# A change to a kernel

A Trainium2 kernel in Tile. Each change is traced through the code before it is run; then its result is given, and at the end why.

## The inputs

From the reference program:

~~~python
kernel_name = 'mk_gps_d1_gnn_r16_1fc262'
~~~

The reference program's inputs, by name, type and shape:

~~~text
x: float32 [3125, 256]
src: int32 [100000]
dst: int32 [100000]
L0_gnn_theta_w: float32 [256, 256]
L0_gnn_theta_b: float32 [256]
L0_gnn_phi_w: float32 [256, 256]
L0_gnn_phi_b: float32 [256]
L0_mix_w_qkv: float32 [1536, 256]
L0_mix_w_out: float32 [256, 512]
L0_mix_b_out: float32 [256]
L0_ffn_Wr: float32 [256, 8]
L0_ffn_br: float32 [8]
L0_ffn_ln_g: float32 [8, 256]
L0_ffn_ln_b: float32 [8, 256]
L0_ffn_W1: float32 [8, 256, 1024]
L0_ffn_b1: float32 [8, 1024]
L0_ffn_W2: float32 [8, 1024, 256]
L0_ffn_b2: float32 [8, 256]
~~~

## The kernel

This version passes the check below. Parts that the changes do not touch are left out, as marked.

~~~python
from contextlib import ExitStack
import concourse.bass as bass
import concourse.tile as tile
from concourse import mybir
from concourse._compat import with_exitstack
from concourse.masks import make_identity
F32 = mybir.dt.float32
BF16 = mybir.dt.bfloat16
I32 = mybir.dt.int32
I16 = mybir.dt.int16
U32 = mybir.dt.uint32
AF = mybir.ActivationFunctionType
OP = mybir.AluOpType
AX = mybir.AxisListType
PSUM = bass.MemoryType.PSUM
DRAM = bass.MemoryType.DRAM
P = 128
N = 3125
NT = 25
NP = NT * P
TAIL = N - (NT - 1) * P
D = 256
NE = 100000
T = 782
EP = P * T
HEADS, DH = 8, 64
INNER = HEADS * DH
E = 8
H = 1024
FC = H // P
DENSE = (5, 6, 7, 1, 0, 2, 3, 4)
SM = 4 + FC
EPS = 1e-5
NEG = -1.0e38
GROUPS = ((12, 25), (6, 12), (1, 6), (0, 1))
STEPS = (240, 161, 228, 126)
CAPS = (512, 256, 256)
G = len(GROUPS)
COL = [sum(STEPS[:g]) for g in range(G + 1)]
FIRST = 4
REST = T - COL[G]
W = 8
WN = 5
KEPT = 6
LAG, STORED, PER_MIX = 6, 4, 6
PER_TILE = (5, 7, 4)
TICK = 1.25
ROWS = 256
KEYS = 391
KR = EP // KEYS
DUMP = NP
MAGIC = 1597463007.0
@with_exitstack
def gps_layer(ctx: ExitStack, tc: tile.TileContext, x, src, dst, thetaT, phiT, gbias, wq, wkvT,
              woT, bout, wr, br, small, w12, b2, out):
    nc = tc.nc
    keep = ctx.enter_context(tc.tile_pool(name="keep", bufs=1))
    dram = ctx.enter_context(tc.tile_pool(name="dram", bufs=1, space=DRAM))
    clock = {"now": 0.0, "edges": 0, "tasks": 0, "pe": 0.0}
    def on_pe(us):
        clock["pe"] = max(clock["pe"], clock["now"]) + us / TICK
    def row_index(ap):
        return bass.IndirectOffsetOnAxis(ap=ap, axis=0)
    issued = []
    ahead = []
    def behind(now):
        for a in now:
            for b in ahead:
                tc.add_manual_dep(a.ins, b.ins.name, mybir.DependencyInfo(
                    mybir.DependencyClass.NoSync, mybir.DependencyReason.DATA), reason="issue order")
        ahead[:] = now
        issued.extend(now)
    moved = []
    def move(queue, to, of):
        now = queue.dma_start(to, of)
        if moved:
            tc.add_manual_dep(now.ins, moved[-1].ins.name, mybir.DependencyInfo(
                mybir.DependencyClass.NoSync, mybir.DependencyReason.DATA), reason="issue order")
        moved[:] = [now]
    def gather(to, table, index):
        got = nc.gpsimd.indirect_dma_start(out=to, out_offset=None, in_=table, in_offset=row_index(index))
        behind([got])
    def scatter(*rows):
        put = []
        for table, index, of in rows:
            put.append(nc.gpsimd.indirect_dma_start(out=table, out_offset=row_index(index), in_=of, in_offset=None))
            for b in put[:-1]:
                tc.declare_no_dep(put[-1].ins, b.ins, reason="distinct rows")
        behind(put)
    b_d = dram.tile([NP, D], F32, name="b_d")
    s_d = dram.tile([EP + 1, D], F32, name="s_d")
    xs_d = [dram.tile([E * cap + 2 * P * (GROUPS[g][1] - GROUPS[g][0]), D], F32, name=f"xs_d{g}")
            for g, cap in enumerate(CAPS)]
    ys_d = [dram.tile([E * cap + 1, D], F32, name=f"ys_d{g}") for g, cap in enumerate(CAPS)]
    ident = keep.tile([P, P], F32, name="ident")
    make_identity(nc, ident)
    win = ExitStack()
    wide = win.enter_context(tc.tile_pool(name="win", bufs=WN))
    mm = win.enter_context(tc.tile_pool(name="mm", bufs=2, space=PSUM))
    early = ExitStack()
    ea = early.enter_context(tc.tile_pool(name="early", bufs=1))
    apart = keep.tile([P, P], F32, name="apart")
    nc.gpsimd.iota(apart, pattern=[[1, P]], base=0, channel_multiplier=-1, allow_small_or_imprecise_dtypes=True)
    before = keep.tile([P, P], F32, name="before")
    nc.vector.tensor_scalar(before, apart, 0.0, None, op0=OP.is_gt)
    def to_next(pool, apart):
        one_more = pool.tile([P, P], F32, name="one_more")
        nc.vector.tensor_scalar(one_more, apart, -1.0, None, op0=OP.is_equal)
        wraps = pool.tile([P, P], F32, name="wraps")
        nc.vector.tensor_scalar(wraps, apart, float(P - 1), None, op0=OP.is_equal)
        return one_more, wraps
    following = to_next(ea, apart)
    one_less = ea.tile([P, P], F32, name="one_less")
    nc.vector.tensor_scalar(one_less, apart, 1.0, None, op0=OP.is_equal)
    wraps_b = ea.tile([P, P], F32, name="wraps_b")
    nc.vector.tensor_scalar(wraps_b, apart, float(1 - P), None, op0=OP.is_equal)
    ones = keep.tile([P, P], F32, name="ones")
    nc.vector.memset(ones, 1.0)
    count = keep.tile([P, E], F32, name="count")
    nc.gpsimd.iota(count, pattern=[[1, E]], base=0, channel_multiplier=0, allow_small_or_imprecise_dtypes=True)
    one_h = keep.tile([P, 1], BF16, name="one_h")
    nc.vector.memset(one_h, 1.0)
    node = keep.tile([P, NT], F32, name="node")
    nc.gpsimd.iota(node, pattern=[[P, NT]], base=0, channel_multiplier=1, allow_small_or_imprecise_dtypes=True)
    lane = node[:, 0:1]
    eps = keep.tile([P, 1], F32, name="eps")
    nc.vector.memset(eps, EPS)
    real = keep.tile([P, 1], F32, name="real")
    nc.vector.tensor_scalar(real, lane, float(TAIL), None, op0=OP.is_lt)
    dstI = ea.tile([P, T], I32, name="dstI")
    srcI = keep.tile([P, T], I32, name="srcI")
    cut = keep.tile([P, T], F32, name="cut")
    x_sb = keep.tile([P, NT, D], F32, name="x_sb")
    SPLIT = GROUPS[0][0]
    xn_lo = keep.tile([P, SPLIT, D], F32, name="xn_lo")
    xn_hi = keep.tile([P, NT - SPLIT, D], F32, name="xn_hi")
    def xn2(i):
        return xn_lo[:, i, :] if i < SPLIT else xn_hi[:, i - SPLIT, :]
    def xnT(i, c=None):
        rows = xn2(i).rearrange("p (c k) -> p c k", c=2)
        return rows if c is None else rows[:, c, :]
    end_i = keep.tile([P, NT], I32, name="end_i")
    to_node = keep.tile([P, G, NT], F32, name="to_node")
    through = keep.tile([P, G, P], BF16, name="through")
    am_w = keep.tile([P, 2, 2 * D], F32, name="am_w")
    bias = keep.tile([1, 2 * D], F32, name="bias")
    wr_sb = keep.tile([P, 2, E], F32, name="wr_sb")
    br_sb = keep.tile([1, E], F32, name="br_sb")
    b2_sb = keep.tile([E, D], F32, name="b2_sb")
    sm = keep.tile([P, SM, E], F32, name="sm")
    table = keep.tile([P, 1], F32, name="table")
    no_edge = keep.tile([P, FIRST, NT], F32, name="no_edge")
    bad = keep.tile([P, 2 * G - 1], F32, name="bad")
    share = keep.tile([P, 2, NT], F32, name="share")
    slot_i = keep.tile([P, 2, NT], I32, name="slot_i")
    from_i = keep.tile([P, 2, NT], I32, name="from_i")
    full = keep.tile([P, E], F32, name="full")
    nc.vector.memset(bad, 0.0)
    def rows_of(of, g):
        n = STEPS[g] if g < G else REST
        return of[P * COL[g]:P * (COL[g] + n)].rearrange("(p t) -> p t", t=n)
    x_rows = x[0:(NT - 1) * P].rearrange("(i p) d -> p i d", p=P)
    def load_x():
        nc.vector.memset(x_sb[:, NT - 1, :], 0.0)
        for i0 in range(0, NT - 1, 6):
            move(nc.sync, x_sb[:, i0:i0 + 6, :], x_rows[:, i0:i0 + 6, :])
        move(nc.sync, x_sb[0:TAIL, NT - 1, :], x[(NT - 1) * P:N])
    def moments(pool, of, n):
        st = pool.tile([P, nc.vector.BN_STATS_DIM], F32, name=f"st{n}")
        nc.vector.bn_stats(st, of)
        mv = pool.tile([P, nc.vector.BN_AGGR_DIM], F32, name=f"mv{n}")
        nc.vector.bn_aggr(mv, st)
        return mv[:, 0:1], mv[:, 1:2]
    def normalize(to, of, mean, rs):
        nc.vector.tensor_scalar(to, of, mean, rs, op0=OP.subtract, op1=OP.mult)
    def norm_stages(work, ps, i, wb=None, b_rows=None, held=None):
        mean, var = moments(work, x_sb[:, i, :], 0)
        rs = work.tile([P, 1], F32, name="rs")
        nc.scalar.activation(rs, var, AF.Sqrt, bias=eps)
        yield
        nc.vector.reciprocal(rs, rs)
        xn = work.tile([P, D], F32, name="xn")
        normalize(xn, x_sb[:, i, :], mean, rs)
        tr = ps.tile([P, 2, P], F32, name="tr")
# ... lines 185 to 189 left out
        if wb is not None:
            bp = ps.tile([P, D], F32, name="bp")
# ... lines 192 to 194 left out
            if i % 5 == 0:
                held["bt"] = work.tile([P, 5, D], F32, name="bt", bufs=2)
# ... lines 197 to 199 left out
    def skewed(pieces, stages):
        pieces = list(pieces)
        for k in range(len(pieces) + max(ago for _, ago in stages)):
            for stage, ago in stages:
                if 0 <= k - ago < len(pieces):
                    next(pieces[k - ago], None)
    def search(pool, work, ps, flat):
        table = flat.rearrange("(r t) -> r t", t=KEYS)
        ends = work.tile([P, 2], I32, name="ends")
# ... lines 209 to 211 left out
        ends_f = work.tile([P, 2], F32, name="ends_f")
        nc.vector.tensor_copy(ends_f, ends)
        row = work.tile([P, NP], I16, name="row")
        nc.gpsimd.iota(row, pattern=[[1, NP]], base=0, channel_multiplier=0)
        past_p = ps.tile([P, NT, 2], F32, name="past_p")
        for k in range(2):
            past = work.tile([P, NP], BF16, name="past")
# ... lines 219 to 221 left out
        run = pool.tile([P, NT], F32, name="run")
        nc.vector.tensor_reduce(run, past_p, AX.X, OP.add)
        keys = {}
        def fetch():
            run_i = pool.tile([P, NT], I32, name="run_i")
            nc.vector.tensor_copy(run_i, run)
            for i in reversed(range(NT)):
                keys[i] = pool.tile([P, KEYS], I32, name=f"keys{i}")
                gather(keys[i], table, run_i[:, i:i + 1])
        return run, keys, fetch
    def places(pool, ps, run, keys, bound, following):
        upto = pool.tile([P, NT + 1], F32, name="upto")
        nc.vector.memset(upto[:, NT:NT + 1], 0.0)
        for i in reversed(range(NT)):
            hit = pool.tile([P, KEYS], BF16, name="hit", bufs=2)
# ... lines 237 to 240 left out
        next_p = ps.tile([P, NT], F32, name="mm")
# ... lines 242 to 244 left out
        has = pool.tile([P, NT], F32, name="has")
        nc.vector.tensor_tensor(has, upto[:, 0:NT], next_p, OP.is_gt)
        nc.vector.tensor_tensor(has, has, upto[:, 0:NT], OP.mult)
        for (i0, i1), most in bound:
            nc.vector.scalar_tensor_tensor(end_i[:, i0:i1], has[:, i0:i1], float(most), has[:, i0:i1], op0=OP.is_le,
                                           op1=OP.mult)
    def borders(pool, ps, firsts, lasts, ok, following):
        n = len(firsts)
        fl = pool.tile([P, 2, n + 1], F32, name="fl")
# ... lines 254 to 258 left out
        next_p = ps.tile([P, n], F32, name="mm")
# ... lines 260 to 262 left out
        to = pool.tile([P, n], F32, name="to")
        nc.vector.tensor_tensor(to, fl[:, 1, 0:n], next_p, OP.not_equal)
        nc.vector.tensor_scalar(to, to, ok, None, op0=OP.mult)
        valid = pool.tile([P, n], F32, name="valid")
        nc.vector.tensor_scalar(valid, fl[:, 1, 0:n], 0.0, None, op0=OP.is_ge)
        nc.vector.tensor_tensor(to, to, valid, OP.mult)
        dump = pool.tile([P, 1], F32, name="dump")
# ... lines 270 to 275 left out
        new = pool.tile([P, P], F32, name="new")
        rows = pool.tile([P, 2, P], F32, name="rows")
        for g in range(n):
            rows_p = ps.tile([P, 2, P], F32, name="mm")
# ... lines 280 to 286 left out
            rows = pool.tile([P, 2, P], F32, name="rows")
# ... lines 288 to 292 left out
    def cuts(dstI, lo, hi):
        nc.vector.tensor_tensor(cut[:, lo + 1:hi], dstI[:, lo + 1:hi], dstI[:, lo:hi - 1], OP.not_equal)
        nc.vector.tensor_scalar(cut[:, lo + 1:hi], cut[:, lo + 1:hi], NEG, None, op0=OP.mult)
    def fold(g, j, t, last):
        if last is not None:
            nc.vector.scalar_tensor_tensor(g[:, j, :], last, cut[:, t:t + 1], g[:, j, :], op0=OP.add, op1=OP.max)
        return g[:, j, :]
    def carry(pool, ps, g, last, chain, carried):
        lt_p = ps.tile([P, 2, P], F32, name="mm")
        for c in range(2):
            nc.tensor.transpose(lt_p[:, c, :], last[:, c * P:(c + 1) * P], ident)
        on_pe(0.7)
        yield 3
        st = pool.tile([P, 2, P], F32, name="ct", bufs=2)
        for c in range(2):
            nc.vector.tensor_tensor_scan(st[:, c, :], through[:, g, :], lt_p[:, c, :],
                                         chain[0][:, c, P - 1:P] if chain else 0.0, op0=OP.add, op1=OP.max)
        chain[:] = [st]
        yield 2
        cr_p = ps.tile([P, D], F32, name="mm")
        for c in range(2):
            nc.tensor.transpose(cr_p[:, c * P:(c + 1) * P], st[:, c, :], ident)
        on_pe(0.7)
        yield 3
        cr = pool.tile([P, D + 1], F32, name=f"cr{g}", bufs=1)
        nc.vector.memset(cr[:, D:D + 1], 1.0)
        nc.vector.tensor_copy(cr[:, 0:D], cr_p)
        carried[g] = cr
    def last_rows(work, i, table):
        r1 = work.tile([P, D], F32, name="r1", bufs=4)
        gather(r1, table, end_i[:, i:i + 1])
        return r1
    def without_edges(ps, i):
        am = ps.tile([P, 2 * D], F32, name="mm")
        nc.tensor.matmul(am, ones[0:1, :], bias, start=True, stop=False)
        for c in range(2):
            nc.tensor.matmul(am, xnT(i, c), am_w[:, c, :], start=False, stop=False)
        nc.tensor.matmul(am[:, D:2 * D], ident, x_sb[:, i, :], start=False, stop=True)
        on_pe(3.1)
        yield 3
        nc.scalar.copy(xn2(i), am[:, 0:D])
        nc.scalar.copy(x_sb[:, i, :], am[:, D:2 * D])
    def roots(work, v):
        y = work.tile([P, 2], F32, name="root")
        nc.vector.tensor_scalar(y.bitcast(I32), v.bitcast(I32), -0.5, MAGIC, op0=OP.mult, op1=OP.add)
        nc.vector.tensor_scalar(v, v, -0.5, None, op0=OP.mult)
        for _ in range(3):
            t = work.tile([P, 2], F32, name="root_t")
            nc.vector.tensor_mul(t, y, y)
            nc.vector.tensor_mul(t, t, v)
            nc.vector.scalar_tensor_tensor(y, t, 1.5, y, op0=OP.add, op1=OP.mult)
        return y
    def token_tile(work, ps, i, r1, slices, carried, top, top_i, newton=False, then=None,
                   also=None):
        xi = x_sb[:, i, :]
        at_once = then is not None
        def after(ticks):
            return min(ticks, 1) if at_once else ticks
        picks = []
        for g in slices:
            picks.append(work.tile([P, P], F32, name="oh", bufs=G))
            nc.vector.tensor_scalar(picks[-1], apart, to_node[:, g, i:i + 1], None, op0=OP.is_equal)
        yield after(3)
        if also is not None:
            while "rows" not in also:
                yield 0.5
            nc.vector.tensor_max(r1, r1, also["rows"])
            nc.vector.tensor_max(r1[0:FIRST, :], r1[0:FIRST, :], also["first"])
        r2 = ps.tile([P, D + 1], F32, name="am")
        for k, g in enumerate(slices):
            while g not in carried:
                yield 1
            nc.tensor.matmul(r2, picks[k], carried[g], start=(k == 0), stop=(k == len(slices) - 1))
        on_pe(0.65 * len(slices))
        yield after(3)
        none = work.tile([P, 1], F32, name="none")
# ... lines 369 to 375 left out
        rs = work.tile([P, 2], F32, name="rs1")
# ... lines 377 to 386 left out
        off = work.tile([P, 1], F32, name="off")
        nc.vector.scalar_tensor_tensor(off, mean, -1.0, rs[:, 0:1], op0=OP.mult, op1=OP.mult)
        xt = work.tile([P, D], F32, name="xt")
        nc.scalar.activation(xt, xi, AF.Identity, bias=off, scale=rs[:, 0:1])
        if then:
            both = work.tile([P, 1], F32, name="both")
# ... lines 393 to 395 left out
        else:
            nc.scalar.activation(xn2(i), xt, AF.Copy, scale=rs[:, 1:2])
        yield after(3)
        tr = ps.tile([P, 2, P], F32, name="mm")
# ... lines 400 to 403 left out
        xtT = work.tile([P, 2, P], F32, name="xtT", bufs=1)
        nc.scalar.copy(xtT, tr)
        yield after(2)
        lg = ps.tile([P, E], F32, name="mm")
# ... lines 408 to 411 left out
        yield after(4)
        nc.vector.max(top, lg)
        nc.vector.max_index(top_i, top, lg)
    def shares(ro, i0, i1, top, top_i, made):
        nt = i1 - i0
        s0, s1 = share[:, 0, i0:i1], share[:, 1, i0:i1]
        nc.vector.tensor_sub(s1, top[:, :, 0], top[:, :, 1])
        nc.scalar.activation(s1, s1, AF.Tanh, scale=0.5)
        which = ro.tile([P, nt, 2], F32, name="which")
        nc.vector.tensor_copy(which, top_i[:, :, 0:2])
        pick = ro.tile([P, 2, nt, E], F32, name="pick")
        for k in range(2):
            nc.vector.tensor_tensor(pick[:, k], which[:, :, k:k + 1].to_broadcast([P, nt, E]),
                                    count[:, None, :].to_broadcast([P, nt, E]), OP.is_equal)
        made.append(pick)
        yield 3
        nc.vector.tensor_scalar(s0, s1, 0.5, 0.5, op0=OP.mult, op1=OP.add)
        nc.vector.tensor_scalar(s1, s1, -0.5, 0.5, op0=OP.mult, op1=OP.add)
    def slots(ro, ps, g, half, i0, i1, pick, taken):
        first, cap = GROUPS[g][0], CAPS[g]
        of_group = (GROUPS[g][1] - first) * P
        nt = i1 - i0
        took = ro.tile([P, nt, E], F32, name="took")
        nc.vector.tensor_add(took, pick[:, 0], pick[:, 1])
        if i1 == NT:
            nc.vector.tensor_scalar(took[:, nt - 1, :], took[:, nt - 1, :], real, None, op0=OP.mult)
        cnt_p = ps.tile([P, 2, nt, E], F32, name="mm")
        nc.tensor.matmul(cnt_p[:, 0], before, took, start=True, stop=True)
        nc.tensor.matmul(cnt_p[:, 1], ones, took, start=True, stop=True)
        goes_on = ro.tile([P, E, nt], F32, name="goes_on")
        nc.vector.memset(goes_on, 1.0)
        nc.vector.memset(goes_on[:, :, 0:1], 0.0)
        yield 3
        tot = ro.tile([P, E, nt], F32, name="tot")
        nc.vector.tensor_copy(tot, cnt_p[:, 1].rearrange("p i e -> p e i"))
        upto = ro.tile([P, E, nt], F32, name="upto_e")
        if taken:
            nc.vector.tensor_copy(upto[:, :, 0], tot[:, :, 0])
            nc.vector.tensor_add(tot[:, :, 0], tot[:, :, 0], taken[-1])
        all_in = ro.tile([P, E, nt], F32, name=f"all_in{half}")
        nc.vector.tensor_tensor_scan(all_in.rearrange("p e i -> p (e i)"), goes_on.rearrange("p e i -> p (e i)"),
                                     tot.rearrange("p e i -> p (e i)"), 0.0, op0=OP.mult, op1=OP.add)
        if taken:
            nc.vector.tensor_copy(tot[:, :, 0], upto[:, :, 0])
        taken.append(all_in[:, :, nt - 1])
        nc.vector.tensor_sub(upto, all_in, tot)
        rank = ro.tile([P, nt, E], F32, name="rank")
        nc.vector.tensor_tensor(rank, cnt_p[:, 0], upto.rearrange("p e i -> p i e"), OP.add)
        over = ro.tile([P, nt, E], F32, name="over")
        nc.vector.tensor_scalar(over, rank, float(cap), None, op0=OP.is_ge)
        lost = ro.tile([P, nt, E], F32, name="lost")
        nc.vector.tensor_tensor(lost, over, took, OP.mult)
        nc.vector.tensor_reduce(bad[:, 1 + 2 * g + half:2 + 2 * g + half], lost.rearrange("p i e -> p (i e)"), AX.X, OP.add)
        yield 1
        base = ro.tile([P, E], F32, name="base")
        nc.vector.tensor_scalar(base, count, float(cap), None, op0=OP.mult)
        nc.vector.tensor_tensor(rank, rank, base[:, None, :].to_broadcast([P, nt, E]), OP.add)
        dump = ro.tile([P, nt], F32, name="dump2")
        nc.vector.tensor_scalar(dump, node[:, i0:i1], float(E * cap - first * P), None, op0=OP.add)
        away = ro.tile([P, nt, E], F32, name="away")
        nc.vector.tensor_tensor(away, dump[:, :, None].to_broadcast([P, nt, E]), rank, OP.subtract)
        nc.vector.tensor_tensor(away, away, over, OP.mult)
        nc.vector.tensor_tensor(rank, rank, away, OP.add)
        yield 1
        mine = ro.tile([P, 2, nt, E], F32, name="mine")
        nc.vector.tensor_tensor(mine, pick, rank[:, None, :, :].to_broadcast([P, 2, nt, E]), OP.mult)
        slot_f = ro.tile([P, 2, nt], F32, name="slot_f")
        nc.vector.tensor_reduce(slot_f, mine, AX.X, OP.add)
        nc.vector.tensor_scalar(from_i[:, :, i0:i1], slot_f, float(E * cap), None, op0=OP.min)
        out2 = ro.tile([P, nt], F32, name="out2")
        nc.vector.tensor_scalar(out2, slot_f[:, 1, :], float(E * cap), float(of_group), op0=OP.is_ge, op1=OP.mult)
        nc.vector.tensor_tensor(slot_f[:, 1, :], slot_f[:, 1, :], out2, OP.add)
        nc.vector.tensor_copy(slot_i[:, :, i0:i1], slot_f)
    def rows_in(i):
        return P if i < NT - 1 else TAIL
    HALF = FC * D
    def first_of(w):
        return w.rearrange("p (c f k) -> p c f k", c=2, f=FC)
    def second_of(w):
        return w.rearrange("p (f d) -> p f d", f=FC)
    def load_w(pool, e, queue, parts=None):
        w = pool.tile([P, 2 * HALF], F32, name="w")
        if parts is None:
            move(queue, w, w12[e])
        else:
            for k in range(0, 2 * HALF, HALF // 2):
                part = slice(k, k + HALF // 2)
                parts.append(lambda part=part: move(queue, w[:, part], w12[e, :, part]))
        return first_of(w[:, 0:HALF]), second_of(w[:, HALF:2 * HALF])
    class Units:
        def __init__(self, ps, act, n, whole=False):
            self.ps, self.act, self.n, self.behind, self.whole = ps, act, n, None, whole
        def run(self, e, w1t, xe, w2t, done, between):
            n = self.n
            hT = []
            for f in range(FC):
                hp = self.ps.tile([P, ROWS], F32, name="hp")
                for c in range(2):
                    nc.tensor.matmul(hp[:, 0:n], w1t[:, c, f, :], xe[:, c, 0:n], start=(c == 0), stop=(c == 1))
                hT.append(self.act.tile([P, ROWS], F32, name="hT", bufs=14))
# ... lines 512 to 519 left out
        def second(self, f):
# ... lines 521 to 529 left out
            for k in range(f * per, (f + 1) * per):
                r, q = k // FC, k % FC
                if q == 0:
                    yp[r] = self.ps.tile([P, D], F32, name="yp")
                nc.tensor.matmul(yp[r], hT[q][:, r * P:(r + 1) * P], w2t[:, q, :], start=(q == 0),
                                 stop=(q == FC - 1 and self.whole))
            on_pe(per * 0.43)
        def last(self):
            for f in range(FC + 1):
                self.second(f)
                yield
    def room(least=0.25):
        return max(least, clock["pe"] - clock["now"] - 2)
    class Stream:
        def __init__(self, wts, act, ps):
            self.wts, self.act, self.ps = wts, act, ps
            self.lots, self.through, self.open = [], set(), True
            self.held = {}
            self.parts = []
        def add(self, g):
            self.lots += [(g, e, h) for e in range(E) for h in range(CAPS[g] // ROWS)]
        def two(self, what, v):
            g, e, h = self.lots[2 * v]
            one = CAPS[g] == 2 * ROWS
            rows = what[g][e * CAPS[g]:e * CAPS[g] + 2 * ROWS]
            return rows.rearrange("(k p s) d -> p k s d", p=P, k=1 if one else 2)
        def at(self, to):
            return xn_hi[:, 4 * to:4 * to + 4, :]
        def as_two(self, rows, v):
            return rows.rearrange("p (k s) d -> p k s d", k=1 if CAPS[self.lots[2 * v][0]] == 2 * ROWS else 2)
        def rows(self, v):
            if 2 * v < len(self.lots) and ("xs", v) not in self.held:
                xs = self.held["xs", v] = self.at(v % 2)
                move(nc.scalar, self.as_two(xs, v), self.two(xs_d, v))
        def turn(self, u):
            if ("xs", u // 2) in self.held and ("tr", u) not in self.held:
                tr = self.held["tr", u] = self.ps.tile([P, 2, ROWS], F32, name="trf", bufs=1)
                for c in range(2):
                    for r in range(ROWS // P):
                        nc.tensor.transpose(tr[:, c, r * P:(r + 1) * P],
                                            self.held["xs", u // 2][:, u % 2 * 2 + r, c * P:(c + 1) * P], ident)
                on_pe(ROWS / P * 0.6)
        def scaled(self, u):
            if ("tr", u) in self.held and ("xe", u) not in self.held:
                e = self.lots[u][1]
                xe = self.held["xe", u] = self.act.tile([P, 2, ROWS], F32, name="xe")
                for c in range(2):
                    nc.scalar.activation(xe[:, c, :], self.held["tr", u][:, c, :], AF.Identity,
                                         bias=sm[:, 2 + c, e:e + 1], scale=sm[:, c, e:e + 1])
        def next_w(self, q, parts=None):
            if q < (G - 1) * E:
                self.held["w", q] = load_w(self.wts, q % E, nc.scalar, parts)
        def part(self):
            if self.parts:
                self.parts.pop(0)()
        def go(self):
# ... lines 586 to 590 left out
            while True:
                if u == len(self.lots):
                    for _ in units.last():
                        yield room()
                    units.behind = None
                    if not self.open:
                        break
                    while u == len(self.lots):
                        yield 1
                if ("xe", u) not in self.held:
                    self.rows(u // 2)
                    yield 8
# ... lines 603 to 608 left out
                if u % 2 == 0:
                    ys = self.at(2) if v % 2 else self.act.tile([P, 4, D], F32, name="ys", bufs=1)
                def done(r, yp, u=u, ys=ys):
                    g, e, h = self.lots[u]
                    nc.tensor.matmul(yp, ident[0:E, e:e + 1].to_broadcast([E, P]), b2_sb, start=False, stop=True)
                    nc.scalar.copy(ys[:, u % 2 * 2 + r, :], yp)
                    if u % 2 and r:
                        move(nc.scalar, self.two(ys_d, u // 2), self.as_two(ys, u // 2))
                        if u + 1 == len(self.lots) or self.lots[u + 1][0] != g:
                            self.through.add(g)
# ... lines 619 to 636 left out
    def spread(pool, i, pick):
        by = pool.tile([P, 2, E], F32, name="by", bufs=1)
        for k in range(2):
            nc.vector.tensor_scalar(by[:, k, :], pick[:, k, 0, :], share[:, k, i:i + 1], None, op0=OP.mult)
        nc.vector.tensor_add(full, by[:, 0, :], by[:, 1, :])
    def dense_tile(act, ps, mm, i, shared, w, next_w, order=range(E), ready=None):
        tr = mm.tile([P, 2, P], F32, name="mm")
        for c in range(2):
            nc.tensor.transpose(tr[:, c, :], xn2(i)[:, c * P:(c + 1) * P], ident)
        xT = act.tile([P, 2, P], F32, name="xT", bufs=1)
        nc.vector.tensor_copy(xT, tr)
        held = {}
        yield 1
        def scaled(k):
            if k < E:
                e = order[k]
                held["xe", e] = act.tile([P, 2, ROWS], F32, name="xe")
                for c in range(2):
                    nc.vector.tensor_scalar(held["xe", e][:, c, 0:P], xT[:, c, :], sm[:, c, e:e + 1],
                                            sm[:, 2 + c, e:e + 1], op0=OP.mult, op1=OP.add)
# ... lines 657 to 659 left out
        o = act.tile([P, D], F32, name="o", bufs=1)
        def second_bias():
            bt_p = mm.tile([E, P], F32, name="mm")
            nc.tensor.transpose(bt_p, full, ident)
            bt = act.tile([E, P], F32, name="bt", bufs=1)
            nc.vector.tensor_copy(bt, bt_p)
            held["bt"] = bt
        def add_bias():
            bb = mm.tile([P, D], F32, name="mm")
            nc.tensor.matmul(bb, held["bt"], b2_sb, start=True, stop=True)
            nc.vector.tensor_add(x_sb[:, i, :], x_sb[:, i, :], bb)
        units = Units(ps, act, P, True)
        for k, e in enumerate(order):
            def done(r, yp, k=k, e=e):
                if k == 0:
                    nc.vector.tensor_scalar(o, yp, full[:, e:e + 1], None, op0=OP.mult)
                else:
                    nc.vector.scalar_tensor_tensor(o, yp, full[:, e:e + 1], o, op0=OP.mult, op1=OP.add)
# ... lines 678 to 687 left out
        for _ in units.last():
# ... lines 689 to 691 left out
    def all_of(steps):
        for _ in steps:
            pass
    ET = mybir.EngineType
# ... lines 696 to 698 left out
    work = first.enter_context(tc.tile_pool(name="first", bufs=3))
    once = first.enter_context(tc.tile_pool(name="once", bufs=1))
    ps1 = first.enter_context(tc.tile_pool(name="first_p", bufs=2, space=PSUM))
    ps0 = first.enter_context(tc.tile_pool(name="past_p", bufs=1, space=PSUM))
    wb = once.tile([P, 2, D], F32, name="wb")
# ... lines 704 to 717 left out
    ea = early.enter_context(tc.tile_pool(name="early2", bufs=1))
    wkv = ea.tile([P, 2, 2 * INNER], F32, name="wkv")
    move(nc.scalar, wkv, wkvT.rearrange("(c p) e -> p c e", p=P))
    mixp = early.enter_context(tc.tile_pool(name="mix", bufs=2))
    p1 = early.enter_context(tc.tile_pool(name="p1", bufs=1, space=PSUM))
    p2 = early.enter_context(tc.tile_pool(name="p2", bufs=2, space=PSUM))
    wq_sb = ea.tile([P, INNER // P, D], F32, name="wq_sb")
    wo_sb = ea.tile([P, INNER // P, D], F32, name="wo_sb")
    ok = ea.tile([P, 1], F32, name="ok")
    cuts(dstI, 0, STEPS[0])
    def loads():
        am_b = ea.tile([1, 3 * D], F32, name="am_b")
# ... lines 730 to 735 left out
        low = ea.tile([1, D], F32, name="low")
        nc.vector.memset(low, NEG)
        zero = ea.tile([P, 1, D], F32, name="zero")
# ... lines 739 to 754 left out
    def order():
# ... lines 756 to 759 left out
        fl = ea.tile([P, 2, n + 1], F32, name="fl")
# ... lines 761 to 766 left out
        prev_p = mm.tile([P, n], F32, name="mm")
        nc.tensor.matmul(prev_p, one_less, fl[:, 1, 1:n + 1], start=True, stop=False)
        nc.tensor.matmul(prev_p, wraps_b, fl[:, 1, 0:n], start=False, stop=True)
        rises = ea.tile([P, T - 1], BF16, name="rises")
# ... lines 771 to 774 left out
        flag = ea.tile([P, 2 * n], F32, name="flag")
# ... lines 776 to 780 left out
        rise = ea.tile([P, 1], F32, name="rise")
# ... lines 782 to 784 left out
        all_p = mm.tile([P, 1], F32, name="mm")
# ... lines 786 to 796 left out
    def first_nodes():
        part = ea.tile([P, REST], I32, name="part")
        nc.vector.tensor_scalar(part, srcI[:, COL[G]:T], P - 1, None, op0=OP.bitwise_and)
        low = ea.tile([P, REST], F32, name="of_lane")
        nc.vector.tensor_scalar(low, part, lane, None, op0=OP.subtract)
        part = ea.tile([P, REST], I32, name="part")
        nc.vector.tensor_scalar(part, srcI[:, COL[G]:T], 7, None, op0=OP.logical_shift_right)
        high = ea.tile([P, REST], F32, name="of_tile")
# ... lines 805 to 808 left out
        some = 7
        for t0 in range(0, REST, some):
            n = min(some, REST - t0)
            ones_of = []
            for name, at, width in (("lanes", low, P), ("tiles", high, FIRST * NT)):
                ones_of.append(ea.tile([P, some, width], BF16, name=name))
# ... lines 815 to 817 left out
            count_p = mm.tile([P, FIRST * NT], F32, name="mm")
# ... lines 819 to 826 left out
    dots_p = p1.tile([P, 4, P], F32, name="dots_p")
    def mixer_weights():
        wm = ea.tile([P, 2 * 2 * HEADS], F32, name="wm")
        wkv_h = wkv.rearrange("p c (h e) -> p (c h) e", e=DH)
        nc.vector.tensor_reduce(wm, wkv_h, AX.X, OP.add)
        nc.vector.tensor_scalar(wm, wm, 1.0 / DH, None, op0=OP.mult)
        nc.vector.tensor_tensor(wkv_h, wkv_h, wm[:, :, None].to_broadcast([P, 4 * HEADS, DH]), OP.subtract)
    def mixer(i):
        kv = p2.tile([P, 2, INNER], F32, name="kv")
# ... lines 836 to 840 left out
        sq = mixp.tile([P, 2 * HEADS, DH], F32, name="sq")
        nc.scalar.activation(sq, kv.rearrange("p k (h e) -> p (k h) e", e=DH), AF.Square)
        vn = mixp.tile([P, INNER], F32, name="vn")
        nc.scalar.copy(vn, kv[:, 1, :])
        yield 3
        var = mixp.tile([P, 2 * HEADS], F32, name="var")
        nc.vector.tensor_reduce(var, sq, AX.X, OP.add)
        yield 2
        rs = mixp.tile([P, 2 * HEADS], F32, name="rsk")
        nc.scalar.activation(rs, var, AF.Sqrt, bias=eps, scale=1.0 / DH)
        yield 2
        nc.vector.reciprocal(rs, rs)
        both = mixp.tile([P, HEADS], F32, name="both")
        nc.vector.tensor_mul(both, rs[:, 0:HEADS], rs[:, HEADS:2 * HEADS])
        kn = mixp.tile([P, HEADS, DH], F32, name="kn")
# ... lines 856 to 862 left out
    def mixer_product():
        yield 6
        dt = ea.tile([P, 4, P], F32, name="dt")
# ... lines 866 to 870 left out
        gs = ea.tile([P, 4, D], F32, name="gs")
        for r in range(4):
            gp = mm.tile([P, D], F32, name="mm")
# ... lines 874 to 876 left out
        for c in range(2):
            mp = mm.tile([P, D], F32, name="mm")
# ... lines 879 to 882 left out
    tasks = []
    def start(task, at=None):
        clock["tasks"] += 1
        tasks.append([clock["now"] if at is None else at, clock["tasks"], task])
    def tick():
        while True:
# ... lines 889 to 892 left out
            before_it = len(issued)
            wait = next(one[2], None)
            if wait is None:
                tasks.remove(one)
            else:
                one[0] += wait
            clock["now"] += len(issued) - before_it
    late = ExitStack()
    at_hand = {}
    chain = []
    def open_late():
        early.close()
        for name, n in (("tok", 2), ("route", 1), ("wts", 3), ("act", 2), ("first", 1)):
            at_hand[name] = late.enter_context(tc.tile_pool(name=name, bufs=n))
        at_hand["ffp"] = late.enter_context(tc.tile_pool(name="ffp", bufs=2, space=PSUM))
        at_hand["amp"] = late.enter_context(tc.tile_pool(name="amp", bufs=1, space=PSUM))
        at_hand["ffn"] = Stream(at_hand["wts"], at_hand["act"], at_hand["ffp"])
        start(at_hand["ffn"].go())
    class Both:
        def tile(self, shape, dt, name):
            return (at_hand["amp"] if name == "am" else mm).tile(shape, dt, name=name)
    both_ps = Both()
    carried = {}
    routed = set()
    def routed_tile(i, *args, **also):
        yield from token_tile(at_hand["tok"], both_ps, i, *args, **also)
        routed.add(i)
    def dispatch(g, half, i0, i1, top, top_i, taken):
        ro = at_hand["route"]
        while not all(i in routed for i in range(i0, i1)) or len(taken) < half:
            yield 1
        yield 1
        made = []
        at = i0 - GROUPS[g][0]
        rest = shares(ro, i0, i1, top[:, at:at + i1 - i0, :], top_i[:, at:at + i1 - i0, :], made)
        start(rest, clock["now"] + next(rest))
        yield from slots(ro, mm, g, half, i0, i1, made[0], taken)
        yield 3 if g == G - 2 else 9
        put = []
        for i in range(i0, i1):
            n = rows_in(i)
            for k in range(2):
                put.append((xs_d[g][:], slot_i[0:n, k, i:i + 1], xn2(i)[0:n]))
        scatter(*put)
    def group(g):
        i0, i1 = GROUPS[g]
        ro = at_hand["route"]
        top = ro.tile([P, i1 - i0, E], F32, name="top")
        top_i = ro.tile([P, i1 - i0, E], U32, name="top_i")
        rows = s_d[0:1 + P * COL[g + 1], :]
        slices = range(g + 1)
        start(carry(at_hand["tok"], mm, g, clock["last"], chain, carried))
        yield STORED if g < G - 1 else 0
        if g == G - 1:
            shared = []
            dense = dense_tile(at_hand["act"], at_hand["ffp"], mm, 0, shared, dense_w, next_dense,
                               DENSE, clock)
            start(routed_tile(0, last_rows(at_hand["tok"], 0, rows), slices, carried, top[:, 0, :], top_i[:, 0, :],
                              newton=True, then=lambda: start(dense), also=ends))
            while 0 not in routed:
                yield 1
            made = []
            yield from shares(ro, 0, 1, top, top_i, made)
            spread(at_hand["act"], 0, made[0])
            shared.append(True)
            clock["shared"] = True
            return
        taken = []
        half = (i0 + i1 + 1) // 2
        waiting = [dispatch(g, 0, i0, half, top, top_i, taken), dispatch(g, 1, half, i1, top, top_i, taken)]
        for one in waiting:
            start(one)
        for i in range(i0, i1):
            start(routed_tile(i, last_rows(at_hand["tok"], i, rows), slices, carried, top[:, i - i0, :],
                              top_i[:, i - i0, :], newton=g > 0))
            yield PER_TILE[g]
        if g == 0:
            start(rest_without_edges())
        while any(t[2] is one for t in tasks for one in waiting):
            yield 1
        yield 5
        at_hand["ffn"].add(g)
        at_hand["ffn"].open = g < G - 2
        if g == 1:
            start(first_maxima())
        if g == G - 2:
            start(verdict())
            yield 40
            dense_half(0, 0, xn_lo[:, 1:1 + FC, :].rearrange("p i d -> p (i d)"))
            yield from last_ends()
    odd = keep.tile([1, 1], I32, name="odd")
    def verdict():
        sum_p = mm.tile([1, 2 * G - 1], F32, name="mm")
        nc.tensor.matmul(sum_p, ones[:, 0:1], bad, start=True, stop=True)
        yield 4
        odd_f = keep.tile([1, 1], F32, name="odd_f")
        nc.vector.tensor_reduce(odd_f, sum_p, AX.X, OP.add)
        nc.vector.tensor_copy(odd, odd_f)
    def rest_without_edges():
        for i in (*range(6, 12), *range(1, 6), 0):
            start(without_edges(mm, i))
            yield 4
    dense_w = {}
    def dense_half(e, k, to, queue=nc.sync):
        move(queue, to, w12[e, :, k * HALF:(k + 1) * HALF])
        dense_w.setdefault(e, {})[k] = (first_of, second_of)[k](to)
    def next_dense(k):
        if k < 3:
            e = DENSE[k + 5]
            dense_w[e] = load_w(at_hand["wts"], e, nc.scalar)
    ends = {}
    def first_maxima():
        i0 = GROUPS[1][0]
        of_k = xn_lo[:, i0:i0 + FIRST, :]
        b_rows = b_d.rearrange("(i p) d -> p i d", p=P)
        def bring(i):
            if i < NT:
                move(nc.sync, xn_lo[:, SPLIT - 2 + i % 2, :], b_rows[:, i, :])
        bring(0)
        yield 8
        for i in range(NT):
            bring(i + 1)
            b = xn_lo[:, SPLIT - 2 + i % 2, :]
            for k in range(FIRST):
                if i == 0:
                    nc.vector.tensor_scalar(of_k[:, k, :], b, no_edge[:, k, 0:1], None, op0=OP.add)
                else:
                    nc.vector.scalar_tensor_tensor(of_k[:, k, :], b, no_edge[:, k, i:i + 1], of_k[:, k, :], op0=OP.add,
                                                   op1=OP.max)
                yield 2
        most = at_hand["first"].tile([P, 2, FIRST], F32, name="most")
        for c in range(2):
            tr = mm.tile([P, FIRST, P], F32, name="mm")
# ... lines 1026 to 1031 left out
        rows_p = mm.tile([FIRST, 2, P], F32, name="mm")
# ... lines 1033 to 1036 left out
        ends["first"] = at_hand["first"].tile([FIRST, D], F32, name="first")
        nc.vector.tensor_copy(ends["first"], rows_p.rearrange("k c p -> k (c p)"))
    def end_ones(j):
        return xn_lo[:, SPLIT - KEPT // 2:SPLIT, :].rearrange("p i (c k) -> p (i c) k", k=P)[:, j, :]
    def last_ends():
        g = G - 1
        tok = at_hand["tok"]
        end_f = tok.tile([P, 1], F32, name="end_f", bufs=1)
        nc.vector.tensor_copy(end_f, end_i[:, 0:1])
        run_at = tok.tile([P, 1], F32, name="run_at", bufs=1)
        nc.vector.tensor_scalar(run_at, lane, float(STEPS[g]), None, op0=OP.mult)
        yield 2
        row_p = mm.tile([P, P], F32, name="mm")
# ... lines 1050 to 1052 left out
        row = tok.tile([P, P], F32, name="end_row", bufs=1)
# ... lines 1054 to 1058 left out
        here_p = mm.tile([P, 1], F32, name="mm")
# ... lines 1060 to 1063 left out
        none = tok.tile([P, 1], F32, name="none_here", bufs=1)
# ... lines 1065 to 1067 left out
    def pick_ends(j, rows):
        if j == 0:
            ends["p"] = at_hand["amp"].tile([P, D + 1], F32, name="am")
        nc.tensor.matmul(ends["p"][:, 0:D], end_ones(j), rows, start=(j == 0), stop=(j == KEPT - 1))
        on_pe(0.5)
        if j == KEPT - 1:
            yield 1.5
            ends["rows"] = at_hand["tok"].tile([P, D], F32, name="kept", bufs=1)
            nc.scalar.activation(ends["rows"], ends["p"][:, 0:D], AF.Identity, bias=ends["none"])
        yield 1
    def combine(g, i, nt):
        y = wide.tile([P, W, D], F32, name="g")
        rows = [y[:, k * (W // 2):k * (W // 2) + nt, :] for k in range(2)]
        for t in range(nt):
            for k in range(2):
                gather(rows[k][:, t, :], ys_d[g][:], from_i[:, k, i + t:i + t + 1])
            yield 1
        yield 10
        while "shared" not in clock:
            yield 1
        for t in range(nt):
            for k, also in enumerate((x_sb[:, i + t, :], rows[0][:, t, :])):
                nc.vector.scalar_tensor_tensor(rows[k][:, t, :], rows[k][:, t, :], share[:, k, i + t:i + t + 1], also,
                                               op0=OP.mult, op1=OP.add)
            yield 1
        n = rows_in(i)
        to = out[i * P:i * P + n] if nt == 1 else out[i * P:(i + nt) * P].rearrange("(t p) d -> p t d", p=P)
        move(nc.sync, to, rows[1][0:n, 0, :] if nt == 1 else rows[1])
    def combines(g):
        i0, i1 = GROUPS[g]
        whole = i1 - (i1 == NT)
        for i in range(i0, whole, W // 2):
            nt = min(W // 2, whole - i)
            start(combine(g, i, nt))
            yield 2 * nt
            if g == 0 and i == i0:
                for k in range(2):
                    dense_half(1, k, wide.tile([P, HALF], F32, name="g"))
        if i1 == NT:
            start(combine(g, NT - 1, 1))
            yield 2
    def finale():
        for g in range(G - 1):
            while g not in at_hand["ffn"].through:
                yield 1
            yield from combines(g)
    def starts(g):
        most = STEPS[g] - KEPT
        n = -(-most // W)
        at = [most * k // n for k in range(n + 1)] + [most + 4, STEPS[g]]
        if g == G - 1:
            at.remove(most + 4)
        return [(a, b - a) for a, b in zip(at, at[1:])]
    def folding():
        for g in range(G):
            last = None
            rows = s_d[1 + P * COL[g]:1 + P * COL[g + 1], :].rearrange("(p t) d -> p t d", t=STEPS[g])
            for w, (t0, n) in enumerate(starts(g)):
                for j in range(n):
                    while clock["edges"] < min(COL[g] + t0 + j + LAG, COL[G]):
# ... lines 1128 to 1155 left out
    for g in range(G):
        for w, (t0, n) in enumerate(starts(g)):
            wins[g, w] = wide.tile([P, W, D], F32, name="g")
# ... lines 1159 to 1174 left out
    with tc.If(wrong > 0), tc.tile_pool(name="general", bufs=1) as ge:
        flat_d = dram.tile([EP], I32, name="flat_d")
        dstI = ge.tile([P, T], I32, name="dstI")
        with tc.tile_pool(name="sort", bufs=1) as so, tc.tile_pool(name="sort_w", bufs=2) as sw, \
                tc.tile_pool(name="sort_p", bufs=1, space=PSUM) as ps:
            LOW = 64
            rec = so.tile([P, T, 2], I32, name="rec")
            raw = so.tile([P, T], I32, name="raw")
            nc.sync.dma_start(raw, dst.rearrange("(p t) -> p t", p=P))
            nc.vector.tensor_scalar(rec[:, :, 0], raw, -1.0, float(N - 1), op0=OP.mult, op1=OP.add)
            raw = so.tile([P, T], I32, name="raw")
            nc.sync.dma_start(raw, src.rearrange("(p t) -> p t", p=P))
            nc.vector.tensor_copy(rec[:, :, 1], raw)
            digit = so.tile([P, T], I32, name="digit")
            key = so.tile([P, T], F32, name="key")
            all1 = so.tile([P, T], F32, name="all1")
            nc.vector.memset(all1, 1.0)
            pos = so.tile([P, T], F32, name="pos")
            posI = so.tile([P, T], I32, name="posI")
            num = so.tile([P, LOW], F32, name="num")
            for step in range(2):
# ... lines 1196 to 1202 left out
                for v in range(kinds):
                    eq = sw.tile([P, T], F32, name="eq")
                    nc.vector.tensor_scalar(eq, key, float(v), None, op0=OP.is_equal)
                    nc.vector.tensor_reduce(num[:, v:v + 1], eq, AX.X, OP.add)
                pre_p = ps.tile([P, LOW], F32, name="pre_p")
                nc.tensor.matmul(pre_p[:, 0:kinds], before, num[:, 0:kinds], start=True, stop=True)
                tot_p = ps.tile([P, LOW], F32, name="tot_p")
                nc.tensor.matmul(tot_p[:, 0:kinds], ones, num[:, 0:kinds], start=True, stop=True)
                tot = sw.tile([P, LOW], F32, name="tot")
                nc.vector.tensor_copy(tot[:, 0:kinds], tot_p[:, 0:kinds])
                base = sw.tile([P, LOW], F32, name="base")
# ... lines 1214 to 1219 left out
                for v in range(kinds):
                    eq = sw.tile([P, T], F32, name="eq")
                    nc.vector.tensor_scalar(eq, key, float(v), None, op0=OP.is_equal)
                    run_ = sw.tile([P, T], F32, name="run")
# ... lines 1224 to 1227 left out
                rec_d = dram.tile([EP, 2], I32, name=f"rec_d{step}")
# ... lines 1229 to 1235 left out
        with tc.tile_pool(name="again", bufs=1) as ag, tc.tile_pool(name="again_w", bufs=2) as aw, \
                tc.tile_pool(name="again_mm", bufs=2, space=PSUM) as ps, \
                tc.tile_pool(name="again_p", bufs=1, space=PSUM) as ps1:
# ... lines 1239 to 1242 left out
            yes = ag.tile([P, 1], F32, name="yes")
# ... lines 1244 to 1251 left out
            for t0 in range(0, T, W):
                n = min(W, T - t0)
                g = aw.tile([P, W, D], F32, name="g")
# ... lines 1255 to 1261 left out
        with tc.tile_pool(name="all", bufs=2) as al, tc.tile_pool(name="all_w", bufs=2) as aw, \
                tc.tile_pool(name="all_p", bufs=2, space=PSUM) as ps, \
                tc.tile_pool(name="all_mm", bufs=1, space=PSUM) as pm:
            for i in range(NT):
                top = al.tile([P, 1, E], F32, name="top")
                top_i = al.tile([P, 1, E], U32, name="top_i")
# ... lines 1268 to 1271 left out
                def next_w(e):
                    if e + 3 < E:
                        w[e + 3] = load_w(aw, e + 3, nc.sync)
# ... lines 1275 to 1278 left out
def kernel(x, src, dst, L0_gnn_theta_w, L0_gnn_theta_b, L0_gnn_phi_w, L0_gnn_phi_b, L0_mix_w_qkv,
# ... lines 1280 to 1309 left out
    args = [nc.dram_tensor(k, v.shape, mybir.dt.from_np(v.dtype), kind="ExternalInput").ap()
            for k, v in arrays.items()]
    args.append(nc.dram_tensor("out", (N, D), F32, kind="ExternalOutput").ap())
# ... lines 1313 to 1316 left out
~~~

## The check

Each version is built for the chip and then run in the instruction-level simulator with its race detector on. The run must end, and the outputs must be finite and agree with the reference within bounds. A version can fail by a data race, a semaphore race, a deadlock, NaN or inf, wrong values, a read of memory that it has not written, or a refusal by the build. The simulator fills memory that was never written with NaN and refuses most reads of bytes that still belong to an earlier tile. Tile gives a tile its slot at its first write; tiles of one tag take their slots in the order in which the code first writes them, while other ready work may be reordered; a deadlock over slots is found when the kernel is built.

## Change 1, to the kernel above

~~~diff
--- before.py
+++ after.py
@@ -347,7 +347,7 @@
         xi = x_sb[:, i, :]
         at_once = then is not None
         def after(ticks):
-            return min(ticks, 1) if at_once else ticks
+            return min(ticks, 2) if at_once else ticks
         picks = []
         for g in slices:
             picks.append(work.tile([P, P], F32, name="oh", bufs=G))
@@ -412,11 +412,12 @@
         yield after(4)
         nc.vector.max(top, lg)
         nc.vector.max_index(top_i, top, lg)
-    def shares(ro, i0, i1, top, top_i, made):
+    def shares(ro, i0, i1, top, top_i, made, wait=0):
         nt = i1 - i0
         s0, s1 = share[:, 0, i0:i1], share[:, 1, i0:i1]
         nc.vector.tensor_sub(s1, top[:, :, 0], top[:, :, 1])
-        nc.scalar.activation(s1, s1, AF.Tanh, scale=0.5)
+        if not wait:
+            nc.scalar.activation(s1, s1, AF.Tanh, scale=0.5)
         which = ro.tile([P, nt, 2], F32, name="which")
         nc.vector.tensor_copy(which, top_i[:, :, 0:2])
         pick = ro.tile([P, 2, nt, E], F32, name="pick")
@@ -424,6 +425,9 @@
             nc.vector.tensor_tensor(pick[:, k], which[:, :, k:k + 1].to_broadcast([P, nt, E]),
                                     count[:, None, :].to_broadcast([P, nt, E]), OP.is_equal)
         made.append(pick)
+        if wait:
+            yield wait
+            nc.scalar.activation(s1, s1, AF.Tanh, scale=0.5)
         yield 3
         nc.vector.tensor_scalar(s0, s1, 0.5, 0.5, op0=OP.mult, op1=OP.add)
         nc.vector.tensor_scalar(s1, s1, -0.5, 0.5, op0=OP.mult, op1=OP.add)
@@ -595,6 +599,8 @@
                     units.behind = None
                     if not self.open:
                         break
+                    if G - 3 in self.through:
+                        nc.scalar.activation(table, eps, AF.Sqrt)
                     while u == len(self.lots):
                         yield 1
                 if ("xe", u) not in self.held:
@@ -924,7 +930,8 @@
         yield 1
         made = []
         at = i0 - GROUPS[g][0]
-        rest = shares(ro, i0, i1, top[:, at:at + i1 - i0, :], top_i[:, at:at + i1 - i0, :], made)
+        rest = shares(ro, i0, i1, top[:, at:at + i1 - i0, :], top_i[:, at:at + i1 - i0, :], made,
+                      15 if g == G - 2 and half == 0 else 0)
         start(rest, clock["now"] + next(rest))
         yield from slots(ro, mm, g, half, i0, i1, made[0], taken)
         yield 3 if g == G - 2 else 9
@@ -941,7 +948,7 @@
         top_i = ro.tile([P, i1 - i0, E], U32, name="top_i")
         rows = s_d[0:1 + P * COL[g + 1], :]
         slices = range(g + 1)
-        start(carry(at_hand["tok"], mm, g, clock["last"], chain, carried))
+        start(carry(at_hand["tok"], mm, g, clock["last"], chain, carried), clock["now"] + (2 if g == G - 1 else 0))
         yield STORED if g < G - 1 else 0
         if g == G - 1:
             shared = []
@@ -964,7 +971,7 @@
             start(one)
         for i in range(i0, i1):
             start(routed_tile(i, last_rows(at_hand["tok"], i, rows), slices, carried, top[:, i - i0, :],
-                              top_i[:, i - i0, :], newton=g > 0))
+                              top_i[:, i - i0, :], newton=g == 1))
             yield PER_TILE[g]
         if g == 0:
             start(rest_without_edges())
@@ -1019,7 +1026,7 @@
                 else:
                     nc.vector.scalar_tensor_tensor(of_k[:, k, :], b, no_edge[:, k, i:i + 1], of_k[:, k, :], op0=OP.add,
                                                    op1=OP.max)
-                yield 2
+                yield 1.4
         most = at_hand["first"].tile([P, 2, FIRST], F32, name="most")
         for c in range(2):
             tr = mm.tile([P, FIRST, P], F32, name="mm")
@@ -1101,11 +1108,15 @@
             start(combine(g, i, nt))
             yield 2 * nt
             if g == 0 and i == i0:
-                for k in range(2):
-                    dense_half(1, k, wide.tile([P, HALF], F32, name="g"))
+                start(when_shared([wide.tile([P, HALF], F32, name="g") for _ in range(2)]))
         if i1 == NT:
             start(combine(g, NT - 1, 1))
             yield 2
+    def when_shared(places):
+        while "shared" not in clock:
+            yield 1
+        for k, place in enumerate(places):
+            dense_half(1, k, place)
     def finale():
         for g in range(G - 1):
             while g not in at_hand["ffn"].through:
~~~

### Trace

1. The diff, hunk by hunk.
- H1: `after` caps waits at 2 ticks, not 1, for tile 0 (`then` given). Trace order only.
- H2: `shares` gains `wait`; the Tanh on `s1` (`share[:, 1, i0:i1]`) can move behind a `yield wait`.
- H3: `Stream.go` adds `activation(table, eps, Sqrt)`; `table`, `eps` are `keep` tiles [128,1].
- H4: `dispatch` passes `wait=15` for g=2, half=0.
- H5: `carry` for g=3 starts 2 ticks later; touches `clock["last"]`, `carried[3]`, tags `mm`, `ct`, `cr3`.
- H6: `newton` is false for g=2 (tiles 1..5).
- H7: `first_maxima` yields 1.4, not 2; touches `xn_lo[:, 6:12]`.
- H8: expert 1's two weight halves, tag `g` of pool `win` (WN=5), are created in `combines` but written in `when_shared`.

2. H2 and H4. For g=2, half = (1+6+1)//2 = 4, so half 0 is tiles 1..3. `next(rest)` runs `tensor_sub`, `which`, `pick`, `made.append(pick)` and returns 15, so `made[0]` exists for `slots`. After 15 ticks comes the Tanh, after 3 more the two `tensor_scalar` lines. Does anything read `share[:, :, 1:4]` sooner? `slots` takes only `pick`. `spread` reads `share[:, k, 0:1]`. `combine` reads it after `self.through` holds 2, after `yield 10`, and after "shared". That needs scatter, `add(2)` and eight expert lots first, far beyond 18 ticks. With `wait=0` the instruction sequence is the old one. The values are unchanged.

3. H3. `eps` is written by `nc.vector.memset(eps, EPS)`; sqrt(1e-5) is finite. `table` is only written here in the printed lines, and nothing printed reads the `keep` one (the `table` of `search` and `gather` are other bindings; `go` sees the outer one). Operands are SBUF fp32 on ScalarE, legal. Its neighbours are the `scalar.copy` of `ys` and `move(nc.scalar, ...)`, which touch other tiles. The Trainium skill, ScalarE: Activation LUTs, warns that a function absent from the active set gives wrong values, and states that the back end puts a load before each activation needing one. So mixing Sqrt, Tanh and Identity costs time only.

4. H6. The branch on `newton` lies in the left-out lines of `token_tile`. g=0 already ran with `newton=g > 0` false, through the same pool `tok` and `both_ps`. Group 2 now takes that branch, with the same shapes per tile. The printed lines read `rs[:, 0:1]` and `rs[:, 1:2]` identically after either branch and show no dependence on g.

5. H5 and H1. `clock["last"]` is evaluated as an argument at the `start` call, so the same rows are named. Are they overwritten in the 2 extra ticks? g=3 is the last folded group; the rows would only be lost if the `win` slot changed owner, and Tile releases a tile after all its accessors, including the later transposes. `token_tile` guards the result with `while g not in carried: yield 1`, and `group` with `while 0 not in routed`. The `r2` group in tag `am` (bufs=1) is created after `while "rows" not in also`, which follows the read of `ends["p"]`. The `mm` tiles of `carry` (bufs=2) now interleave differently with tile 0's `tr` and `lg`: `lt_p` is written, read 3 ticks on, `cr_p` written 2 ticks later. Tile 0's `tr` comes only after `carried[3]` exists, so these two never overlap. The point where `then` starts `dense` is left out.

6. H7. 25×4 yields: 200 ticks become 140. The start is unchanged (after `add(1)`, so after group 1's scatter of `xn_lo[:, 6:12]` was traced). Trip i=0: `bring(1)` writes row 11, reads row 10; i=1: `bring(2)` writes row 10 after trip 0's four reads were traced, reads row 11; i=24: `bring(25)` does nothing, reads row 10. `of_k` is rows 6..9. The later writers, `dense_half(0, 0, xn_lo[:, 1:9])` and `end_ones` (rows 9..11), now lie further behind the loop's end. `no_edge` is written in the early phase. Finishing earlier widens the margin.

7. H8, names. `dense_w[1]` used to be filled right after the first `combine` started; now it is filled once `clock["shared"]` is set. DENSE puts expert 1 fourth. The lookup `w[e]` is in the left-out lines of `dense_tile`, which receives `clock` as `ready`. `done` needs `full`, written by `spread` just before "shared", so at most the first experts run ahead of it. A lookup of expert 1 before "shared" is not shown by any printed line.

8. H8, slots. Tag `g` has 5 slots. Group 0 is (12,25): whole = 24, combines at i=12, 16, 20 (nt=4), then i=24 (nt=1). Before: first writes y12, Wa, Wb, y16, y20, y24, so y24 waited for y12's release. Now `tile()` takes no slot, and the order depends on when "shared" is set. If it is set late: y12, y16, y20, y24, then group 1's y6 (nt=4), y10 (nt=2) if `through` holds 1, and then Wa, Wb.

9. Can the late order cycle? With six y tiles written before "shared", y10's gather on the Pool queue waits for y12's release. y12's readers need `x_sb`, `share[:, k, 12:16]` and its gathers, and are traced after "shared". `behind` chains gathers in trace order, so tile 0's `last_rows` gather, if traced after y10's, would wait behind it. y12's release does not depend on that gather by data: the `scalar_tensor_tensor` lines read only rows 12..15, and the `out` move follows the previous `move` in the chain. In the old order the sixth tile y24 had the same position, and two of five slots were pinned by weights; now none is pinned before "shared". The early pressure is lower.

10. Wa and Wb then wait for slots held by y tiles. The `move` chain orders them: `when_shared` polls each tick and issues both moves at once, while each `combine` needs nt ticks after "shared" before its `out` move. So if five y tiles hold all slots, Wa's move is traced before y12's `out` move, which is chained behind it by `add_manual_dep`; Wa needs y12's slot, whose release needs that `out` move. That is a cycle. It requires at least four y tiles written before "shared" (4 + Wa = 5, Wb blocked), or five.

11. Count the y tiles at "shared". `combines(0)` starts y12, then y16 at +8, y20 at +16, y24 at +24 ticks. With three y tiles plus Wa, Wb the five slots just fit; y24 then waits only for y12. With four, Wb waits for y12's release while y12's `out` move waits for Wb's move. Step 9's relief holds only before "shared". The timing: `finale` starts in left-out lines, after the `wins` windows, which occupy tag `g` until folding ends. Tile 0 also starts at folding's end, and "shared" follows about 25 to 30 ticks later (carry 2+3+2+3, tile 0's capped waits now doubled, shares 3). Each gather also advances `clock["now"]` by one, but tasks wake by their own `one[0]`, where y24 starts at +24. The race is close: H1 and H5 push "shared" later by several ticks. The `shared` poll in `combine` after 4+10 ticks shows "shared" falls later than about +14.

12. Weighing. Steps 2 to 7 close. The one fault in reach is the slot cycle of steps 10 and 11, found at build, and it needs y24's first gather traced before "shared". `carry` finishes near +10; tile 0 then has roughly five waits of at most 2 and `shares` 3 more, near +21 to +24, against y24 at +24 or later if `finale` starts with or after group 3. The estimate puts "shared" slightly first. The riskiest access is Wb's write, closed by `bufs=WN` holding y12, y16, y20, Wa, Wb. The forecast is a pass, with deadlock the alternative.

Verdict before the run: it passes the check (chance of passing: 62 in 100).

### Result

The version deadlocked.

~~~text
DeadlockException: Deadlock detected!
Tile g_9107 (needed by I-9318, InstDMACopy from kernel.py::75) is waiting for a slot of tag 'g' (without tag= or offset=, a tile's tag is its name) of pool 'win' (bufs=5); all of that tag's slots are held by g_9053, g_9106, g_9127, g_9220, g_9302.
Tile hp_9456 (needed by I-9457, InstMatmult from kernel.py::514) is waiting for a slot of tag 'hp' (without tag= or offset=, a tile's tag is its name) of pool 'ffp' (bufs=2); all of that tag's slots are held by hp_9436, hp_9441.
If the tiles on a line above must be live at the same time, raise bufs= for their tag or give some of them another tag.
  line 1324, in kernel: with tile.TileContext(nc) as tc:
~~~

## Trying a fix

Step 10 found it, at step 11's count of four: g_9107 is Wb, its write I-9318 the `move`; g_9053, g_9127, g_9220, g_9302 are y12, y16, y20, y24, and g_9106 is Wa. The tail combine must trace its gathers after both weight moves; hp_9456 likely only follows.

~~~diff
--- before.py
+++ after.py
@@ -1109,6 +1109,9 @@
             yield 2 * nt
             if g == 0 and i == i0:
-                start(when_shared([wide.tile([P, HALF], F32, name="g") for _ in range(2)]))
+                pending = [wide.tile([P, HALF], F32, name="g") for _ in range(2)]
+                start(when_shared(pending))
         if i1 == NT:
+            while pending:
+                yield 1
             start(combine(g, NT - 1, 1))
             yield 2
@@ -1118,4 +1121,5 @@
         for k, place in enumerate(places):
             dense_half(1, k, place)
+        places.clear()
     def finale():
         for g in range(G - 1):
~~~

At most y12, y16 and y20 are written before Wa and Wb, which makes five tiles for `WN = 5`. y24 then waits for y12, whose `out` move follows weight moves that already have slots. The list is emptied after both moves, and group 3 sets "shared" without `finale`, so the poll ends. Later tracing of y24 and of groups 1 and 2 shifts the gather order; a second hidden slot or ordering fault is the remaining risk. Chance of passing: 84 in 100.

The patched version passed the check.

The pass bears out that ordering y24 behind both weight moves removes the deadlock; the patched version was not run on a chip. It cures the fault and keeps every hunk's aim. It gives up any overlap of y24's gathers, and of the combines of groups 1 and 2, with the wait for "shared". "The tail combine must trace its gathers after both weight moves" is too strong: holding back an earlier `combine` also leaves the two slots. The patch leaves the lines of tag `hp` alone and passed, which agrees with "hp_9456 likely only follows"; the path from the slot cycle to `hp` lies partly in left-out lines.

## Why change 1 failed

The rule comes from the check's description, the message and the code: a tag `g` tile takes one of `bufs=WN` slots at its first write, and `move` chains each DMA behind the previous one with `add_manual_dep`. A write that waits for a slot must not precede, in that chain, the DMA whose end frees the slot.

Before the change, the halves were written 2 * nt = 8 ticks after the first `combine` started and before the second one, taking slots two and three ahead of every `out` move.

On a chip. The build stops while the instructions are being ordered, so no program exists and nothing reaches a chip.

The trace in hindsight. Steps 10 and 11 found this cycle, and step 12 dismissed it with "The estimate puts "shared" slightly first."

Its numbers disagree with step 11. That step gave "about 25 to 30 ticks" for "shared", later than y24 at 8+8+8 = +24 if both counts start together, which means deadlock. Step 12 replaced this with "+21 to +24" and gave no correction. It also assumed that `finale` starts with or after group 3.

The printed code showed that nothing limits the count: `combines` keeps starting `combine` whatever "shared" does, and `bufs=WN` closes nothing once a fourth `y` is written. In step 11, the poll in `combine` does not show when "shared" falls.

To carry over. When a change delays a tile's first write in a shared pool tag, count how many tiles of that tag can be written first, and check whether their releases are chained behind the delayed write. A line that keeps the count low enough for the delayed tiles to find slots closes this risk; a tick estimate with a margin near zero does not.
